# A change to a kernel

A Trainium2 kernel in raw Bass. Each change is traced through the code before it is run; then its result is given, and at the end why.

## The reference

~~~python
import numpy as np
import jax
import jax.numpy as jnp
def _softmax(x, axis=-1):
    return jax.nn.softmax(x, axis=axis)
def _gelu(x):
    return jax.nn.gelu(x, approximate=True)
def _silu(x):
    return jax.nn.silu(x)
def _sigmoid(x):
    return jax.nn.sigmoid(x)
def _layernorm(x, axis=-1, eps=1e-05):
    m = jnp.mean(x, axis=axis, keepdims=True)
    v = jnp.var(x, axis=axis, keepdims=True)
    return (x - m) / jnp.sqrt(v + eps)
def _scatter_add(tgt, idx, src, axis=0):
    return tgt.at[idx].add(src)
def _segment_sum(src, seg, n):
    return jax.ops.segment_sum(src, seg, n)
kernel_name = 'mk_flamingo_gated_d1_seqx_r4_55e778'
def setup_inputs(seed: int=0):
    np.random.seed(seed)
    _w = jnp.asarray
    def _rec_inputs():
        import jax
        import jax.numpy as jnp
        _rk = jax.random.key(seed)
        x = -0.000125 + 0.9999 * jax.random.normal(jax.random.fold_in(_rk, 1), (4, 512, 512), jnp.float32)
        _lenS = 512 - jax.random.randint(jax.random.fold_in(_rk, 7), (4,), 0, max(1, 512 // 4) + 1, jnp.int32)
        _lenS2 = 512 - jax.random.randint(jax.random.fold_in(_rk, 8), (4,), 0, max(1, 512 // 4) + 1, jnp.int32)
        itok_BxS_13_99985 = jax.random.randint(jax.random.fold_in(_rk, 11), (4, 512), 13, 99986, jnp.int32)
        _ctx_2048P = jax.random.normal(jax.random.fold_in(_rk, 12), (4, 16, 512), jnp.float32)
        _ctx_2048c = jax.random.dirichlet(jax.random.fold_in(_rk, 512), 0.3 * jnp.ones((16,), jnp.float32), (4, 512))
        _ctx_2048t = jnp.einsum('bsk,bkd->bsd', _ctx_2048c, _ctx_2048P)
        _ctx_2048t = _ctx_2048t * jax.lax.rsqrt(jnp.mean(jnp.square(_ctx_2048t)) + 1e-12) * 0.953939
        ctx_2048 = 6.82029e-06 + 0.0200006 * (_ctx_2048t + 0.3 * jax.random.normal(jax.random.fold_in(_rk, 612), (4, 512, 512), jnp.float32))
        _g = jax.random.normal(jax.random.fold_in(_rk, 9001), (2, 1), jnp.float32)
        _g = jnp.sign(_g) * jnp.maximum(jnp.abs(_g), 1.0) + (_g == 0) * 1.0
        g_xattn = _g[0]
        g_ffn = _g[1]
        return (x, itok_BxS_13_99985, ctx_2048, g_xattn, g_ffn)
    x, itok_BxS_13_99985, ctx_2048, g_xattn, g_ffn = _rec_inputs()
    def _L0_xattn_setup():
        import jax, jax.numpy as jnp
        import numpy as np
        B, S, D = (4, 1024, 512)
        E = 4
        F = 2048 // E
        VOCAB = 25000
        key = jax.random.key(seed)
        k1, k2, k3, k4, k5 = jax.random.split(key, 5)
        hidden_states = jax.random.normal(k1, (B, S, D), dtype=jnp.float32)
        token_ids = jax.random.randint(k2, (B, S), 0, VOCAB, dtype=jnp.int64)
        Wg = jax.random.normal(k3, (E, F, D), dtype=jnp.float32) * 0.02
        Wu = jax.random.normal(k4, (E, F, D), dtype=jnp.float32) * 0.02
        Wd = jax.random.normal(k5, (E, D, F), dtype=jnp.float32) * 0.02
        return {'hidden_states': hidden_states, 'token_ids': token_ids, 'Wg': Wg, 'Wu': Wu, 'Wd': Wd}
    _L0_xattn_all = _L0_xattn_setup()
    _L0_xattn_in = {k: v for k, v in _L0_xattn_all.items() if k in ()}
    del _L0_xattn_all
    def _L0_ffn_setup():
        import jax, jax.numpy as jnp
        import numpy as np
        HIDDEN = 512
        INTER = 1408
        B, S = (2, 512)
        def _ternary(key, shape):
            return jax.random.randint(key, shape, -1, 2).astype(jnp.float32)
        key = jax.random.key(seed)
        ks = jax.random.split(key, 7)
        x = jax.random.normal(ks[0], (B, S, HIDDEN), dtype=jnp.float32)
        gate_w = _ternary(ks[1], (INTER, HIDDEN))
        up_w = _ternary(ks[2], (INTER, HIDDEN))
        down_w = _ternary(ks[3], (HIDDEN, INTER))
        gate_s = jax.random.uniform(ks[4], (INTER,), minval=0.01, maxval=0.1, dtype=jnp.float32)
        up_s = jax.random.uniform(ks[5], (INTER,), minval=0.01, maxval=0.1, dtype=jnp.float32)
        down_s = jax.random.uniform(ks[6], (HIDDEN,), minval=0.01, maxval=0.1, dtype=jnp.float32)
        return {'x': x, 'gate_w': gate_w, 'up_w': up_w, 'down_w': down_w, 'gate_s': gate_s, 'up_s': up_s, 'down_s': down_s}
    _L0_ffn_all = _L0_ffn_setup()
    _L0_ffn_in = {k: v for k, v in _L0_ffn_all.items() if k in ('gate_w', 'up_w', 'down_w', 'gate_s', 'up_s', 'down_s')}
    del _L0_ffn_all
    return {'x': x, 'itok_BxS_13_99985': itok_BxS_13_99985, 'ctx_2048': ctx_2048, 'g_xattn': g_xattn, 'g_ffn': g_ffn, 'L0_ffn_gate_w': _L0_ffn_in['gate_w'], 'L0_ffn_up_w': _L0_ffn_in['up_w'], 'L0_ffn_down_w': _L0_ffn_in['down_w'], 'L0_ffn_gate_s': _L0_ffn_in['gate_s'], 'L0_ffn_up_s': _L0_ffn_in['up_s'], 'L0_ffn_down_s': _L0_ffn_in['down_s']}
def reference(x, itok_BxS_13_99985, ctx_2048, g_xattn, g_ffn, L0_ffn_gate_w, L0_ffn_up_w, L0_ffn_down_w, L0_ffn_gate_s, L0_ffn_up_s, L0_ffn_down_s):
    import jax
    import jax.numpy as jnp
    def _L0_xattn_ref(hidden_states, token_ids, Wg, Wu, Wd):
        import jax, jax.numpy as jnp
        import numpy as np
        B, S, D = (4, 1024, 512)
        E = 4
        F = 2048 // E
        VOCAB = 25000
        tokens_per_expert = VOCAB // E
        tid = jnp.clip(token_ids, 0, VOCAB - 1)
        expert_ids = jnp.minimum(tid // tokens_per_expert, E - 1)
        out = jnp.zeros_like(hidden_states)
        for e in range(E):
            g = jax.nn.silu(jnp.einsum('bsd,fd->bsf', hidden_states, Wg[e]))
            u = jnp.einsum('bsd,fd->bsf', hidden_states, Wu[e])
            y = jnp.einsum('bsf,df->bsd', g * u, Wd[e])
            out = jnp.where((expert_ids == e)[..., None], y, out)
        return out
    def _L0_ffn_ref(x, gate_w, up_w, down_w, gate_s, up_s, down_s):
        import jax, jax.numpy as jnp
        import numpy as np
        HIDDEN = 512
        INTER = 1408
        B, S = (2, 512)
        def _ternary(key, shape):
            return jax.random.randint(key, shape, -1, 2).astype(jnp.float32)
        b, s, h = x.shape
        xf = x.reshape(b * s, h)
        g = jnp.einsum('th,ih->ti', xf, gate_w) * gate_s
        u = jnp.einsum('th,ih->ti', xf, up_w) * up_s
        hdn = jax.nn.silu(g) * u
        out = jnp.einsum('ti,hi->th', hdn, down_w) * down_s
        return out.reshape(b, s, -1)
    x = x + jnp.tanh(g_xattn[0]) * _L0_xattn_ref(_layernorm(x, axis=-1), itok_BxS_13_99985, ctx_2048, ctx_2048, ctx_2048)
    x = x + jnp.tanh(g_ffn[0]) * _L0_ffn_ref(_layernorm(x, axis=-1), L0_ffn_gate_w, L0_ffn_up_w, L0_ffn_down_w, L0_ffn_gate_s, L0_ffn_up_s, L0_ffn_down_s)
    return x
_drawn_inputs = setup_inputs
def setup_inputs(seed=0):
    import zlib
    import numpy as np
    out = dict(_drawn_inputs(seed))
    spreads = {}
    factors = {}
    for name, (base, spread) in spreads.items():
        noise = np.random.default_rng([zlib.crc32(name.encode()), seed]).standard_normal(out[name].shape)
        drawn = base * np.exp(spread * noise) if base else spread * noise
        out[name] = jnp.asarray(drawn.astype(out[name].dtype))
    for name, factor in factors.items():
        out[name] = (out[name] * factor).astype(out[name].dtype)
    return out
~~~

## The kernel

This version passes the check below. Parts that the changes do not touch are left out, as marked.

~~~python
from contextlib import ExitStack
import concourse.bass as bass
from concourse import mybir
from concourse.bass import ds
F32 = mybir.dt.float32
F32R = mybir.dt.float32r
FP16 = mybir.dt.float16
I32 = mybir.dt.int32
U32 = mybir.dt.uint32
ALU = mybir.AluOpType
ACT = mybir.ActivationFunctionType
AX = mybir.AxisListType.X
P = 128
TOKENS = 2048
D = 512
KC = D // P
EXPERTS = 4
VOCAB = 25000
PER_EXPERT = VOCAB // EXPERTS
TILES = TOKENS // P
STEPS = TILES + EXPERTS - 1
CT = TOKENS // P
INTER = 1408
IC = INTER // P
BLOCK = 4
BLOCKS = TILES // BLOCK
PIECE = INTER // 2
PIECES = 2 * KC * 2
RING = 6
ROWS = 8
POOL_LO = 6
POOL_LO_LATE = 14
RAWS = 4
EPS = 1e-5
LO_BITS = (1 << 12) - 1
PASSES = [(0, 0), (1, 0), (0, 1)]
CTX_WORDS = EXPERTS * KC * 2 * D
XBUF_WORDS = BLOCK * 2 * D
PREP_AT = {5: 0, 6: 1, 7: 2, 8: 3}
def ring_slot(k):
    return (k + 4) % RING
def row_slot(b, t):
    return (RING + BLOCK * b + t) % ROWS
def down_slot(c):
    return 2 + (c + 3) % 4
def build(nc, x, ids, ctxT, g_x, g_f, guT, dwT, gate_s, up_s, down_s, out):
    scratch = nc.dram_tensor("x1_rows", [2 * TOKENS + STEPS * P, D], F32).ap()
# ... lines 48 to 51 left out
    with ExitStack() as ctx:
        def sb(name, shape, dt):
            return ctx.enter_context(nc.sbuf_tensor(name, shape, dt))
        def psum(name):
            return ctx.enter_context(nc.psum_tensor(name, [P, D], F32))
        def sem(name):
            return ctx.enter_context(nc.semaphore(name))
        work_base = (nc.sbuf_base + 31) // 32 * 32
        work = sb("work", [P, CTX_WORDS + XBUF_WORDS], F32R)
        wgu_base = nc.sbuf_base
        wgu = sb("wgu", [P, 2 * KC, 2, INTER], F32R)
        raw_base = nc.sbuf_base
        raw = sb("raw", [P, RAWS, PIECE], F32)
# ... lines 65 to 84 left out
        tiles = sb("tiles", [1, 2, STEPS], I32)
# ... lines 86 to 97 left out
        def rt(name, shape, dt):
            count = 1
            for n in shape[1:]:
                count *= n
            at = route_at[0]
            route_at[0] = (at + count * (2 if dt == FP16 else 4) + 31) // 32 * 32
            assert route_at[0] <= wgu_base + wgu_bytes - ctx_in_bytes
            return nc.alloc_sbuf_tensor_at(name, shape, dt, offset=at)
        ids_i = rt("ids_i", [P, CT], I32)
        ids_f = rt("ids_f", [P, CT], F32)
        at_least = rt("at_least", [P, EXPERTS + 1, CT], F32)
# ... lines 109 to 113 left out
        tri = rt("tri", [P, P], FP16)
        ones16 = rt("ones16", [P, P], FP16)
        before = rt("before", [P, 2, EXPERTS], F32)
        pad_i = rt("pad_i", [P, EXPERTS], I32)
        pad = rt("pad", [P, EXPERTS], F32)
        pad_end = rt("pad_end", [P, EXPERTS], F32)
        end = rt("end", [P, EXPERTS], F32)
        small = [rt(f"small{n}", [P, EXPERTS], F32) for n in range(6)]
# ... lines 122 to 124 left out
        rank = rt("rank", [P, CT], F32)
        place_i = rt("place_i", [P, 2, CT], I32)
        low_i = rt("low_i", [P, 2, CT], I32)
        high_i = rt("high_i", [P, 2, CT], I32)
        low = rt("low", [P, 2, CT], F32)
        high = rt("high", [P, 2, CT], F32)
        iota_p = rt("iota_p", [P, P], F32)
        token = rt("token", [P, CT], F32)
        dump = rt("dump", [P, STEPS], F32)
        tile_at = rt("tile_at", [1, STEPS], F32)
        is_low = [rt(f"is_low{n}", [P, CT, P], FP16) for n in range(2)]
        is_high = rt("is_high", [P, CT, 3, STEPS], FP16)
        is_high2 = rt("is_high2", [P, CT, TILES], FP16)
        table = rt("table", [P, 3, STEPS], F32)
        empty = rt("empty", [P, 2, STEPS], F32)
        owner = rt("owner", [1, 4, STEPS], F32)
        bank = [psum(f"bank{n}") for n in range(8)]
        z_ps, y_ps, g_ps, u_ps = bank[0], bank[1], bank[0], bank[1]
        acc_ps = bank[2:6]
        xt_ps, ht_ps = bank[6], bank[7]
        def hslot(c):
            return hp[2 if c == IC - 1 else c % 2]
        def xbuf(b):
            base = CTX_WORDS - XBUF_WORDS * (b % 2)
            return work[:, ds(base, XBUF_WORDS)]
        def xpart(b, u, s):
            base = CTX_WORDS - XBUF_WORDS * (b % 2)
            return work[:, ds(base + (2 * u + s) * D, D)]
        def hpart(s, last=False):
            if last:
                return hp[0][:, s, :]
            return work[:, CTX_WORDS + (2 + s) * D:CTX_WORDS + (3 + s) * D]
        def ctx_w(e, c, s):
            return work[:, ds(e * (KC * 2 * D) + (c * 2 + s) * D, D)]
        def down_w(c, s):
            return work[:, (c * 2 + s) * D:(c * 2 + s + 1) * D]
        names = """ids_in small_in consts route_pe route_sb route_step tables_ready
            piece_landed piece_hi piece_lo down_hi down_lo x_landed stored rows_a rows_b
            bn_parts bn_mv var_ready rstd_ready xn_ready xt_done xhi_ready xlo_ready
            z_done y_done silu_ready h_ready ht_done hhi_ready hlo_ready u_done d_done rows_ready
            scaled gates_ready dsb_ready ctx_hi ctx_lo out_stored index_now held
            check_landed bits_done sums_done loose_step loose_ready loose_counted flag_ready
            acc_done oidx_ready table_loaded""".split()
        S = {n: sem(n) for n in names}
# ... lines 169 to 171 left out
        def hold(eng):
            eng.sem_inc(S["held"])
        def ctx_lo(eng, n):
            eng.wait_ge(S["ctx_hi"], n + 1)
            eng.tensor_tensor(ctx_w(n // KC, n % KC, 1), ctx_in[:, n // KC, n % KC, :],
                              ctx_w(n // KC, n % KC, 0).bitcast(F32), ALU.subtract)\
               .then_inc(S["ctx_lo"], 1)
        block = ctx.enter_context(nc.Block())
        @block.sync
        def _(sp):
            sp.dma_start(ids_i[:, :], ids).then_inc(S["ids_in"], 16)
            for e in range(EXPERTS):
                sp.dma_start(ctx_in[:, e], ctx_v[e]).then_inc(ctx_landed[e], 16)
            for s, src in enumerate((gate_s, up_s)):
                sp.dma_start(gs[:, s, :], src).then_inc(S["small_in"], 16)
            sp.wait_ge(S["table_loaded"], 1)
            for s, src in enumerate((g_x, g_f)):
                sp.dma_start(gg[:, s:s + 1], src.partition_broadcast(P)).then_inc(S["small_in"], 16)
            sp.dma_start(dsb[:, :], down_s.partition_broadcast(P)).then_inc(S["small_in"], 16)
            def piece_at(q):
                return sp.snap(q % RAWS), sp.snap(q // 2), sp.snap(q % 2), sp.snap(q - RAWS + 1), sp.snap(16 * q)
            def piece(at, row, half_):
                sp.dma_start(raw[:, ds(at, 1), :], gu_v[:, ds(row, 1), ds(half_, 1), :])\
                  .then_inc(S["piece_landed"], 16)
            for q in range(RAWS):
                if q:
                    sp.wait_ge(S["piece_landed"], 16 * q)
                piece(q % RAWS, q // 2, q % 2)
            def check_row(c):
                sp.dma_start(checked[:, ds(c % 2, 1), :], dw_v[ds(c, 1)].bitcast(I32)
                             .rearrange("c p h -> p c h")).then_inc(S["check_landed"], 16)
            check_row(0)
            sp.wait_ge(S["check_landed"], 16)
            check_row(1)
            def next_piece(q):
                *at, split, all_before = piece_at(q)
                sp.wait_ge(S["piece_landed"], all_before)
                hold(sp)
                sp.wait_ge(S["piece_lo"], split)
                hold(sp)
                piece(*at)
            with sp.Fori(RAWS, RAWS + IC - 2) as q:
                next_piece(q)
                c, c_before, c_checked = sp.snap(q - 2), sp.snap(16 * (q - 2)), sp.snap(q - 2)
                sp.wait_ge(S["check_landed"], c_before)
                hold(sp)
# ... lines 218 to 222 left out
            def load_rows(b):
                for half_, landed in enumerate((S["rows_a"], S["rows_b"])):
                    t = BLOCK * b + 2 * half_
                    at = row_slot(b, 2 * half_)
                    sp.dma_start(rows[:, at:at + 2, :], x1_v[:, t:t + 2, :]).then_inc(landed, 16)
                    if b == 0 and half_ == 0:
                        sp.wait_ge(S["stored"], 16 * 16)
            sp.wait_ge(S["stored"], 16 * (BLOCK + EXPERTS - 1))
            load_rows(0)
            for c in range(IC):
                if c < 4:
                    sp.wait_ge(S["stored"], 16 * (TILES + c))
                else:
                    sp.wait_ge(S["down_lo"], c - 3)
                sp.dma_start(rows[:, down_slot(c), :], dw_v[c]).then_inc(down_landed[c % 4], 16)
# ... lines 238 to 246 left out
        def _(pool):
            pool.memset(half[:, :], -0.5).then_inc(S["consts"], 1)
            pool.memset(ident[:, :], 0.0).then_inc(S["consts"], 1)
            pool.memset(ones16[:, :], 1.0).then_inc(S["consts"], 1)
            pool.wait_ge(S["consts"], 3)
            pool.affine_select(out=ident[:, :], in_=ident[:, :], compare_op=ALU.not_equal, fill=1.0,
                               base=0, pattern=[[-1, P]], channel_multiplier=1).then_inc(S["consts"], 1)
            pool.affine_select(out=tri[:, :], in_=ones16[:, :], compare_op=ALU.is_gt, fill=0.0,
                               base=0, pattern=[[1, P]], channel_multiplier=-1).then_inc(S["consts"], 1)
            exact = dict(allow_small_or_imprecise_dtypes=True)
            pool.iota(iota_p[:, :], pattern=[[1, P]], base=0, channel_multiplier=0, **exact)\
                .then_inc(S["consts"], 1)
            pool.iota(token[:, :], pattern=[[1, CT]], base=0, channel_multiplier=CT, **exact)\
                .then_inc(S["consts"], 1)
            pool.iota(dump[:, :], pattern=[[P, STEPS]], base=TOKENS, channel_multiplier=1, **exact)\
                .then_inc(S["consts"], 1)
            pool.iota(tile_at[:, :], pattern=[[P, STEPS]], base=0, channel_multiplier=0, **exact)\
                .then_inc(S["consts"], 1)
            pool.wait_ge(S["consts"], 9)
            def gather(at, index):
                pool.indirect_dma_start(
                    rows[:, at, :], None, x, bass.IndirectOffsetOnAxis(ap=index, axis=0))\
                    .then_inc(S["x_landed"], 16)
            def store(at, index):
                pool.indirect_dma_start(
                    scratch, bass.IndirectOffsetOnAxis(ap=index, axis=0), rows[:, at, :], None)\
                    .then_inc(S["stored"], 16)
            def inverse_std(m):
                pool.wait_ge(S["var_ready"], m + 1)
                pool.tensor_tensor(rstd[:, 0:1], ve[:, 0:1], half[:, :], ALU.pow)\
                    .then_inc(S["rstd_ready"], 1)
            def first_inverse_std(t):
                pool.wait_ge(S["var_ready"], STEPS + t + 2)
                pool.tensor_tensor(rstd[:, 1 + t:3 + t], ve[:, 1 + t:3 + t],
                                   half[:, :].to_broadcast([P, 2]), ALU.pow).then_inc(S["rstd_ready"], 2)
            pool.memset(low_bits, 0).then_inc(S["bits_done"], 1)
            for n in range(POOL_LO):
                ctx_lo(pool, n)
            pool.wait_ge(S["tables_ready"], 1)
            for k in range(5):
                if k:
                    pool.wait_ge(S["x_landed"], 16 * k)
                gather(ring_slot(k), gidx[:, k:k + 1])
                if k == 2:
                    for n in range(POOL_LO_LATE, EXPERTS * KC):
                        ctx_lo(pool, n)
                if k in (1, 2):
                    inverse_std(k - 1)
            inverse_std(2)
            inverse_std(3)
            pool.wait_ge(S["x_landed"], 16 * 5)
            gather(ring_slot(5), gidx[:, 5:6])
            pool.wait_ge(S["tables_ready"], 2)
            pool.wait_ge(S["rows_ready"], 1)
            store(ring_slot(0), sidx[:, 0:1])
            with pool.Fori(0, 2) as i:
                for j in range(RING):
                    k = 2 + RING * i + j
                    inverse_std(k + 2)
                    pool.wait_ge(S["x_landed"], 16 * (k + 4))
                    pool.tensor_copy(inow[:, 0:1], gidx[:, ds(k + 4, 1)]).then_inc(S["index_now"], 1)
                    pool.wait_ge(S["stored"], 16 * (k - 1))
# ... lines 309 to 315 left out
            for k in range(14, STEPS + 1):
                if k + 2 < STEPS:
                    inverse_std(k + 2)
                elif k < STEPS:
                    first_inverse_std(2 * (k + 2 - STEPS))
                if k + 4 < STEPS:
                    pool.wait_ge(S["stored"], 16 * (k - 1))
                    pool.wait_ge(S["x_landed"], 16 * (k + 4))
                    gather(ring_slot(k + 4), gidx[:, k + 4:k + 5])
                pool.wait_ge(S["stored"], 16 * (k - 1))
# ... lines 326 to 328 left out
            for b in range(BLOCKS):
# ... lines 330 to 332 left out
                for u in range(BLOCK):
# ... lines 334 to 341 left out
                    pool.indirect_dma_start(
                        out, bass.IndirectOffsetOnAxis(ap=oidx[:, BLOCK * b + t:BLOCK * b + t + 1], axis=0),
                        rows[:, row_slot(b, t), :], None).then_inc(done, 16)
        @block.scalar
        def _(act):
            act.wait_ge(S["consts"], 1)
            act.activation(gg[:, 0:1], half[:, :], ACT.Silu).then_inc(S["table_loaded"], 1)
            for e in range(EXPERTS):
# ... lines 350 to 354 left out
            def x_hi(m, b, u, turned=xt_ps):
                act.wait_ge(S["xt_done"], m + 1)
                act.activation(xpart(b, u, 0), turned[:, :], ACT.Copy).then_inc(S["xhi_ready"], 1)
            def h_hi(k, last=False):
                act.wait_ge(S["ht_done"], k + 1)
                act.activation(hpart(0, last), ht_ps[:, :], ACT.Copy).then_inc(S["hhi_ready"], 1)
            def silu(k):
                act.wait_ge(S["z_done"], k + 1)
                act.activation(sh[:, :], z_ps[:, :], ACT.Silu).then_inc(S["silu_ready"], 1)
            def piece_hi(q):
                act.wait_ge(S["piece_landed"], 16 * (q + 1))
                act.activation(wgu[:, ds(q // 2, 1), 0, ds(q % 2 * PIECE, PIECE)],
                               raw[:, ds(q % RAWS, 1), :], ACT.Copy).then_inc(S["piece_hi"], 1)
            def piece_sum(q):
                act.wait_ge(S["piece_lo"], q + 1)
                act.activation(junk[:, :], wgu[:, ds(q // 2, 1), 1, ds(q % 2 * PIECE, PIECE)].bitcast(F32),
                               ACT.Abs, accum_out=lo_sums[:, ds(q, 1)]).then_inc(S["sums_done"], 1)
# ... lines 372 to 387 left out
            x_hi(21, 0, 0, bank[4])
            act.wait_ge(S["y_done"], STEPS - 1)
            x_hi(22, 0, 1, bank[5])
            h_hi(18, last=True)
            def down_hi(c):
                act.wait_ge(down_landed[c % 4], 16 * (c // 4 + 1))
                act.activation(down_w(c, 0), rows[:, down_slot(c), :], ACT.Copy).then_inc(S["down_hi"], 1)
            def chunk(b, c):
                n = STEPS + IC * b + c
                act.wait_ge(S["z_done"], n + 1)
                act.wait_ge(S["hlo_ready"], n)
                act.activation(sh[:, :], g_ps[:, :], ACT.Silu, scale=gs[:, 0, c:c + 1])\
                   .then_inc(S["silu_ready"], 1)
                act.wait_ge(S["h_ready"], n + 1)
                act.activation(hslot(c)[:, 0, :], sh[:, :], ACT.Copy).then_inc(S["hhi_ready"], 1)
            def mlp_block(b, first=False, last=False):
                for c in range(IC):
                    chunk(b, c)
                    if first:
                        for d in range(3 * c, min(3 * c + 3, IC)):
                            down_hi(d)
                    if c - 1 in PREP_AT and not last:
                        t = PREP_AT[c - 1]
                        x_hi(STEPS + BLOCK * (b + 1) + t, b + 1, (t + 2) % BLOCK)
# ... lines 412 to 416 left out
        def _(dve):
            steps = [0]
            def then(ins):
                steps[0] += 1
                ins.then_inc(S["route_step"], 1)
                dve.wait_ge(S["route_step"], steps[0])
# ... lines 423 to 433 left out
            dve.tensor_tensor_scan(seen[:, :, :].rearrange("p e c -> p (e c)"), ones_f[:, :],
                                   of[:, :, :].rearrange("p e c -> p (e c)"), 0.0, ALU.mult, ALU.add)
            then(dve.tensor_reduce(here[:, :], of[:, :, :], AX, ALU.add))
            dve.tensor_copy(here16[:, :], here[:, :]).then_inc(S["route_sb"], 1)
            dve.wait_ge(S["route_pe"], 1)
            then(dve.tensor_copy(before[:, :, :].rearrange("p a e -> p (a e)"), bank[2][:, 0:2 * EXPERTS]))
            then(dve.tensor_scalar(pad_i[:, :], before[:, 1, :], float(P - 1), None, ALU.add))
            then(dve.tensor_scalar(pad_i[:, :], pad_i[:, :], -P, None, ALU.bitwise_and))
            then(dve.tensor_copy(pad[:, :], pad_i[:, :]))
            dve.tensor_tensor_scan(pad_end[:, :], ones_f[:, 0:EXPERTS], pad[:, :], 0.0, ALU.mult, ALU.add)
            then(dve.tensor_tensor_scan(end[:, :], ones_f[:, 0:EXPERTS], before[:, 1, :], 0.0,
                                        ALU.mult, ALU.add))
            pad_start, start, offset, prior, first, gap = small
            dve.tensor_tensor(pad_start[:, :], pad_end[:, :], pad[:, :], ALU.subtract)
            dve.tensor_tensor(start[:, :], end[:, :], before[:, 1, :], ALU.subtract)
            then(dve.tensor_tensor(prior[:, :], seen[:, :, CT - 1], here[:, :], ALU.subtract))
            dve.tensor_tensor(gap[:, :], pad_start[:, :], start[:, :], ALU.subtract)
            then(dve.tensor_tensor(offset[:, :], before[:, 0, :], pad_start[:, :], ALU.add))
            then(dve.scalar_tensor_tensor(out=first[:, :], in0=offset[:, :], scalar=-1.0,
                                          in1=prior[:, :], op0=ALU.add, op1=ALU.subtract))
            def by_token(a):
                return a[:, :].unsqueeze(2).to_broadcast([P, EXPERTS, CT])
            then(dve.tensor_tensor(pos[0][:, :, :], seen[:, :, :], by_token(first), ALU.add))
            dve.tensor_tensor(pos[1][:, :, :], pos[0][:, :, :], of[:, :, :], ALU.mult)
            then(dve.tensor_tensor(pos[2][:, :, :], of[:, :, :], by_token(gap), ALU.mult))
            dve.tensor_reduce(slot[:, :], pos[1][:, :, :].rearrange("p e c -> p c e"), AX, ALU.add)
            then(dve.tensor_reduce(shift[:, :], pos[2][:, :, :].rearrange("p e c -> p c e"), AX, ALU.add))
            dve.tensor_copy(place_i[:, 0, :], slot[:, :])
            then(dve.tensor_tensor(rank[:, :], slot[:, :], shift[:, :], ALU.subtract))
            then(dve.tensor_copy(place_i[:, 1, :], rank[:, :]))
            dve.tensor_scalar(low_i[:, :, :], place_i[:, :, :], P - 1, None, ALU.bitwise_and)
            then(dve.tensor_scalar(high_i[:, :, :], place_i[:, :, :], 7, None, ALU.logical_shift_right))
            dve.tensor_copy(low[:, :, :], low_i[:, :, :])
            then(dve.tensor_copy(high[:, :, :], high_i[:, :, :]))
            dve.wait_ge(S["consts"], 9)
            def per(a, n):
                return a.unsqueeze(2).to_broadcast([P, CT, n])
            def across(n):
                return iota_p[:, 0:n].unsqueeze(1).to_broadcast([P, CT, n])
            then(dve.tensor_tensor(is_high[:, :, 0, :], per(high[:, 0, :], STEPS), across(STEPS),
                                   ALU.is_equal))
            dve.tensor_tensor(is_high[:, :, 1, :], is_high[:, :, 0, :], per(token[:, :], STEPS), ALU.mult)
            dve.tensor_tensor(is_high[:, :, 2, :], is_high[:, :, 0, :], per(rank[:, :], STEPS), ALU.mult)
            for c in (slice(0, CT // 2), slice(CT // 2, CT)):
                dve.tensor_tensor(is_low[0][:, c, :], per(low[:, 0, :], P)[:, c, :], across(P)[:, c, :],
                                  ALU.is_equal).then_inc(S["route_sb"], 1)
            dve.tensor_scalar(owner[:, 0, :], tile_at[:, :], pad_end[0:1, 0:1], None, ALU.is_ge)
            then(dve.tensor_scalar(owner[:, 1, :], tile_at[:, :], pad_end[0:1, 1:2], None, ALU.is_ge))
            then(dve.tensor_tensor(owner[:, 0, :], owner[:, 0, :], owner[:, 1, :], ALU.add))
            then(dve.scalar_tensor_tensor(out=owner[:, 2, :], in0=tile_at[:, :],
                                          scalar=pad_end[0:1, 2:3], in1=owner[:, 0, :],
                                          op0=ALU.is_ge, op1=ALU.add))
            then(dve.tensor_scalar(owner[:, 3, :], tile_at[:, :], pad_end[0:1, 3:4], None, ALU.is_ge))
            dve.tensor_copy(tiles[:, :, :], owner[:, 2:4, :])
            dve.wait_ge(S["route_pe"], 2)
            dve.tensor_copy(gidx[:, :], bank[3][:, STEPS:2 * STEPS]).then_inc(S["tables_ready"], 1)
            then(dve.tensor_copy(table[:, :, :].rearrange("p a k -> p (a k)"), bank[3][:, 0:3 * STEPS]))
            then(dve.tensor_scalar(empty[:, 0, :], table[:, 0, :], -1.0, 1.0, ALU.mult, ALU.add))
            then(dve.tensor_tensor(empty[:, 1, :], empty[:, 0, :], dump[:, :], ALU.mult))
            dve.tensor_tensor(sidx[:, :], empty[:, 1, :], table[:, 2, :], ALU.add)\
               .then_inc(S["tables_ready"], 1)
            dve.tensor_tensor(is_low[1][:, :, :], per(low[:, 1, :], P), across(P), ALU.is_equal)
            then(dve.tensor_tensor(is_high2[:, :, :], per(high[:, 1, :], TILES), across(TILES),
                                   ALU.is_equal))
            dve.tensor_tensor(is_high2[:, :, :], is_high2[:, :, :], per(token[:, :], TILES), ALU.mult)\
               .then_inc(S["route_sb"], 1)
            def stats(m, at):
                dve.bn_stats(bn[:, 0, :], rows[:, ds(at, 1), :]).then_inc(S["bn_parts"], 1)
                dve.wait_ge(S["bn_parts"], m + 1)
                hold(dve)
                dve.bn_aggr(mv[:, 0, :], bn[:, 0, :]).then_inc(S["bn_mv"], 1)
                dve.wait_ge(S["bn_mv"], m + 1)
                dve.tensor_scalar(ve[:, 0:1], mv[:, 0, 1:2], EPS, None, ALU.add)\
                   .then_inc(S["var_ready"], 1)
            def norm(m, at):
                dve.wait_ge(S["rstd_ready"], m + 1)
                dve.wait_ge(S["xt_done"], m) if not isinstance(m, int) or m else None
                dve.tensor_scalar(xn[:, :], rows[:, ds(at, 1), :], mv[:, 0, 0:1], rstd[:, 0:1],
                                  ALU.subtract, ALU.mult).then_inc(S["xn_ready"], 1)
            def first_stats(t):
                m = STEPS + t
                for i in range(2):
                    dve.bn_stats(bn[:, i, :], rows[:, row_slot(0, t + i), :]).then_inc(S["bn_parts"], 1)
                for i in range(2):
                    dve.wait_ge(S["bn_parts"], m + i + 1)
                    dve.bn_aggr(mv[:, 1 + t + i, :], bn[:, i, :]).then_inc(S["bn_mv"], 1)
                dve.wait_ge(S["bn_mv"], m + 2)
                dve.tensor_scalar(ve[:, 1 + t:3 + t], mv[:, 1 + t:3 + t, 1], EPS, None, ALU.add)\
                   .then_inc(S["var_ready"], 2)
            def first_norm(t):
                m = STEPS + t
                dve.wait_ge(S["rstd_ready"], m + 1)
                if t:
                    dve.wait_ge(S["xt_done"], m - 1)
                dve.tensor_scalar((tmp, xn)[t % 2][:, :], rows[:, row_slot(0, t), :],
                                  mv[:, 1 + t, 0:1], rstd[:, 1 + t:2 + t],
                                  ALU.subtract, ALU.mult).then_inc(S["xn_ready"], 1)
            def x_lo(m, b, u, turned=xt_ps):
                dve.wait_ge(S["xhi_ready"], m + 1)
                dve.tensor_tensor(xpart(b, u, 1), turned[:, :], xpart(b, u, 0).bitcast(F32), ALU.subtract)\
                   .then_inc(S["xlo_ready"], 1)
            def landed(k):
                dve.wait_ge(S["x_landed"], 16 * (k + 1))
            def hidden(k):
                dve.wait_ge(S["silu_ready"], k + 1)
                dve.tensor_tensor(sh[:, :], z_ps[:, :], sh[:, :], ALU.mult).then_inc(S["h_ready"], 1)
            def h_lo(k, last=False):
                dve.wait_ge(S["hhi_ready"], k + 1)
                dve.tensor_tensor(hpart(1, last), ht_ps[:, :], hpart(0, last).bitcast(F32), ALU.subtract)\
                   .then_inc(S["hlo_ready"], 1)
            def update(k):
                at = ring_slot(k)
                dve.wait_ge(S["y_done"], k + 1)
                dve.scalar_tensor_tensor(out=rows[:, ds(at, 1), :], in0=y_ps[:, :].unsqueeze(1),
                                         scalar=tg[:, 0:1], in1=rows[:, ds(at, 1), :],
                                         op0=ALU.mult, op1=ALU.add).then_inc(S["rows_ready"], 1)
            def piece_lo(q):
                dve.wait_ge(S["piece_hi"], q + 1)
                at = ds(q % 2 * PIECE, PIECE)
                dve.tensor_tensor(wgu[:, ds(q // 2, 1), 1, at], raw[:, ds(q % RAWS, 1), :],
                                  wgu[:, ds(q // 2, 1), 0, at].bitcast(F32), ALU.subtract)\
                   .then_inc(S["piece_lo"], 1)
            def check(c):
                dve.wait_ge(S["check_landed"], 16 * (c + 1))
                dve.wait_ge(S["bits_done"], c + 1)
                dve.scalar_tensor_tensor(out=low_bits.unsqueeze(1), in0=checked[:, ds(c % 2, 1), :],
                                         scalar=LO_BITS, in1=low_bits.unsqueeze(1),
                                         op0=ALU.bitwise_and, op1=ALU.bitwise_or)\
                   .then_inc(S["bits_done"], 1)
            def step(k):
                h_lo(k - 1)
                norm(k + 1, ring_slot(k + 1))
                landed(k + 2)
                stats(k + 2, ring_slot(k + 2))
                piece_lo(k - 1)
                hidden(k)
                x_lo(k + 1, 0, 0)
                update(k - 1)
            dve.wait_ge(S["ctx_lo"], POOL_LO)
            landed(0)
            stats(0, ring_slot(0))
            ctx_lo(dve, 6)
            norm(0, ring_slot(0))
            ctx_lo(dve, 7)
            ctx_lo(dve, 8)
            x_lo(0, 0, 0)
            ctx_lo(dve, 9)
            ctx_lo(dve, 10)
            landed(1)
            stats(1, ring_slot(1))
            ctx_lo(dve, 11)
            norm(1, ring_slot(1))
            ctx_lo(dve, 12)
            ctx_lo(dve, 13)
            hidden(0)
            x_lo(1, 0, 0)
            landed(2)
            stats(2, ring_slot(2))
            with dve.Fori(1, IC + 1) as k:
                step(k)
                check(k - 1)
            dve.wait_ge(S["gates_ready"], 1)
            dve.tensor_scalar(dsb[:, :], dsb[:, :], tg[:, 1:2], None, ALU.mult).then_inc(S["dsb_ready"], 1)
            dve.wait_ge(S["route_pe"], 3)
            dve.tensor_copy(oidx[:, :], bank[4][:, 0:TILES]).then_inc(S["oidx_ready"], 1)
            dve.wait_ge(S["bits_done"], IC + 1)
            dve.tensor_reduce(loose[:, 1:2], low_bits, AX, ALU.max).then_inc(S["loose_step"], 1)
            with dve.Fori(IC + 1, PIECES + 1) as k:
                step(k)
            h_lo(16)
# ... lines 604 to 610 left out
            first_norm(1)
            dve.wait_ge(S["sums_done"], PIECES)
            dve.tensor_reduce(loose[:, 0:1], lo_sums[:, :], AX, ALU.add).then_inc(S["loose_step"], 1)
            update(16)
            dve.wait_ge(S["loose_step"], 2)
# ... lines 616 to 636 left out
            def down_lo(c):
                dve.wait_ge(S["down_hi"], c + 1)
                dve.tensor_tensor(down_w(c, 1), rows[:, down_slot(c), :], down_w(c, 0).bitcast(F32),
                                  ALU.subtract).then_inc(S["down_lo"], 1)
            def chunk(b, c):
                n = STEPS + IC * b + c
                dve.wait_ge(S["silu_ready"], n + 1)
                dve.wait_ge(S["u_done"], n - STEPS + 1)
                dve.scalar_tensor_tensor(out=sh[:, :], in0=u_ps[:, :], scalar=gs[:, 1, c:c + 1],
                                         in1=sh[:, :], op0=ALU.mult, op1=ALU.mult)\
                   .then_inc(S["h_ready"], 1)
                dve.wait_ge(S["hhi_ready"], n + 1)
                dve.tensor_tensor(hslot(c)[:, 1, :], sh[:, :],
                                  hslot(c)[:, 0, :].bitcast(F32), ALU.subtract)\
                   .then_inc(S["hlo_ready"], 1)
            def prepare(b, t):
                m = STEPS + BLOCK * b + t
                at = row_slot(b, t)
                if t == 0:
                    dve.wait_ge(S["rows_a"], 16 * (b + 1))
                if t == 2:
                    dve.wait_ge(S["rows_b"], 16 * (b + 1))
                stats(m, at)
                norm(m, at)
            def scale(b, u):
                n = BLOCK * b + u
                buf = (tmp, xn)[u % 2]
                dve.wait_ge(S["acc_done"], n + 1)
                if u >= 2:
                    dve.wait_ge(S["rows_ready"], STEPS + n - 1)
                dve.tensor_tensor(buf[:, :].unsqueeze(1), acc_ps[u][:, :].unsqueeze(1),
                                  dsb[:, :].unsqueeze(1), ALU.mult).then_inc(S["scaled"], 1)
            def add(b, u):
                at = row_slot(b, (u + 2) % BLOCK)
                dve.wait_ge(S["scaled"], BLOCK * (b + 1) + u + 1)
                dve.tensor_tensor(rows[:, ds(at, 1), :], rows[:, ds(at, 1), :],
                                  (tmp, xn)[u % 2][:, :].unsqueeze(1), ALU.add)\
                   .then_inc(S["rows_ready"], 1)
            def finish(b):
                dve.wait_ge(S["rows_ready"], STEPS + BLOCK * b)
                for u in range(0, BLOCK, 2):
                    scale(b, u)
                    scale(b, u + 1)
                    add(b, u)
                    add(b, u + 1)
# ... lines 682 to 693 left out
                    if c in PREP_AT and not last:
                        if PREP_AT[c] == 0:
                            dve.wait_ge(S["rows_ready"], STEPS + BLOCK * b)
                        prepare(b + 1, PREP_AT[c])
            dve.sem_inc(S["scaled"], BLOCK)
            mlp_block(0, first=True)
            with dve.Fori(1, BLOCKS - 1) as b:
                mlp_block(b)
            mlp_block(BLOCKS - 1, last=True)
            finish(BLOCKS - 1)
        @block.tensor
        def _(pe):
            pe.wait_ge(S["consts"], 9)
            pe.wait_ge(S["route_sb"], 1)
            pe.matmul(bank[2][:, 0:EXPERTS], tri[:, :], here16[:, :], start=True, stop=True)
            pe.matmul(bank[2][:, EXPERTS:2 * EXPERTS], ones16[:, :], here16[:, :], start=True, stop=True)\
              .then_inc(S["route_pe"], 1)
            for c in range(CT):
                if c % (CT // 2) == 0:
                    pe.wait_ge(S["route_sb"], 2 + c // (CT // 2))
                mm = pe.matmul(bank[3][:, 0:3 * STEPS], is_low[0][:, c, :],
                               is_high[:, c, :, :].rearrange("p a k -> p (a k)"),
                               start=c == 0, stop=c == CT - 1)
            mm.then_inc(S["route_pe"], 1)
            def first_turn_x(t):
                pe.wait_ge(S["xn_ready"], STEPS + t + 1)
                for c in range(KC):
                    mm = pe.transpose(bank[2 + t][:, c * P:(c + 1) * P],
                                      (tmp, xn)[t % 2][:, c * P:(c + 1) * P], ident[:, :])
                mm.then_inc(S["xt_done"], 1)
            def turn_x(m):
                pe.wait_ge(S["xn_ready"], m + 1)
                if not isinstance(m, int) or m:
                    pe.wait_ge(S["xlo_ready"], m)
                for c in range(KC):
                    mm = pe.transpose(xt_ps[:, c * P:(c + 1) * P], xn[:, c * P:(c + 1) * P], ident[:, :])
                mm.then_inc(S["xt_done"], 1)
            def expert_product(out_ps, part, e):
                last = len(PASSES) * KC - 1
                for n in range(last + 1):
                    (s, w), c = PASSES[n // KC], n % KC
                    mm = pe.matmul(out_ps[:, :], part(s)[:, c * P:(c + 1) * P], ctx_w(e, c, w),
                                   start=n == 0, stop=n == last)
                return mm
            def expert(k):
                return pe.value_load(tiles[0:1, 0, ds(k, 1)], min_val=0, max_val=EXPERTS - 1)
            def first_product(k, e=None):
                e = expert(k) if e is None else e
                expert_product(z_ps, lambda s: xpart(0, 0, s), e).then_inc(S["z_done"], 1)
            def turn_h(k):
                pe.wait_ge(S["h_ready"], k + 1)
                for c in range(KC):
                    mm = pe.transpose(ht_ps[:, c * P:(c + 1) * P], sh[:, c * P:(c + 1) * P], ident[:, :])
                mm.then_inc(S["ht_done"], 1)
            def second_product(k, tiles_done=1):
                expert_product(y_ps, lambda s: hpart(s, last=isinstance(k, int) and k == STEPS - 1),
                               expert(k)).then_inc(S["y_done"], tiles_done)
            def before_first(k):
                pe.wait_ge(S["xlo_ready"], k + 1)
            def before_second(k):
                pe.wait_ge(S["hlo_ready"], k + 1)
                if not isinstance(k, int) or k:
                    pe.wait_ge(S["rows_ready"], k)
            pe.wait_ge(S["route_sb"], 4)
            for c in range(CT):
                mm = pe.matmul(bank[4][:, 0:TILES], is_low[1][:, c, :], is_high2[:, c, :],
                               start=c == 0, stop=c == CT - 1)
            mm.then_inc(S["route_pe"], 1)
            pe.wait_ge(S["tables_ready"], 1)
            e_0 = expert(0)
            pe.wait_ge(S["ctx_lo"], pe.snap(KC * e_0 + KC))
            hold(pe)
            turn_x(0)
            before_first(0)
            first_product(0, e_0)
            turn_x(1)
            turn_h(0)
            pe.wait_ge(S["ctx_lo"], EXPERTS * KC)
            with pe.Fori(1, PIECES + 1) as k:
                before_first(k)
                first_product(k)
                turn_x(k + 1)
                before_second(k - 1)
                second_product(k - 1)
                turn_h(k)
            before_first(17)
            first_product(17)
            turn_x(18)
            before_second(16)
            second_product(16)
            turn_h(17)
            first_turn_x(0)
            first_turn_x(1)
            before_first(18)
            def last_tiles(empty):
                if empty:
                    pe.sem_inc(S["z_done"], 1)
                else:
                    first_product(18)
                before_second(17)
                pe.wait_ge(S["loose_ready"], 1)
                pe.matmul(ht_ps[0:1, 0:1], loose[:, 3:4], half[:, :], start=True, stop=True)\
                  .then_inc(S["loose_counted"], 1)
                second_product(17, 2 if empty else 1)
                first_turn_x(2)
                first_turn_x(3)
                pe.wait_ge(S["flag_ready"], 1)
                turn_h(18)
                if not empty:
                    before_second(18)
                    second_product(18)
            no_18 = pe.value_load(tiles[0:1, 1, STEPS - 1:STEPS], min_val=0, max_val=1)
            with pe.If(no_18 > 0):
                last_tiles(empty=True)
            with pe.Else():
                last_tiles(empty=False)
            def inner_product(out_ps, b, row, c, passes):
                last = len(passes) * KC - 1
                for n in range(last + 1):
                    (w, s), h = passes[n // KC], n % KC
                    moving = xbuf(b).rearrange("p (u s h j) -> p s h u j", u=BLOCK, s=2, h=KC)[:, s, h]
                    mm = pe.matmul(out_ps[:, :], wgu[:, row + h, w, c * P:(c + 1) * P], moving,
                                   start=n == 0, stop=n == last)
                return mm
            def down_product(b, c, passes):
                pe.wait_ge(S["hlo_ready"], STEPS + IC * b + c + 1)
                pe.wait_ge(S["down_lo"], c + 1)
                for u in range(BLOCK):
                    if c == 0:
                        pe.wait_ge(S["scaled"], BLOCK * b + u + 1)
                    for n, (w, s) in enumerate(passes):
                        mm = pe.matmul(acc_ps[u][:, :], hslot(c)[:, s, u * P:(u + 1) * P],
                                       down_w(c, w), start=c == 0 and n == 0,
                                       stop=c == IC - 1 and n == len(passes) - 1)
                    if c == IC - 1:
                        mm.then_inc(S["acc_done"], 1)
            def second_mlp(passes):
                with pe.Fori(0, BLOCKS) as b:
                    pe.wait_ge(S["xlo_ready"], STEPS + BLOCK * (b + 1))
                    for c in range(IC):
# ... lines 834 to 838 left out
                        pe.wait_ge(S["h_ready"], n)
                        inner_product(u_ps, b, KC, c, passes).then_inc(S["u_done"], 1)
                        if c - 1 in PREP_AT:
                            with pe.If(b < BLOCKS - 1):
# ... lines 843 to 855 left out
def kernel(x, itok_BxS_13_99985, ctx_2048, g_xattn, g_ffn, L0_ffn_gate_w, L0_ffn_up_w,
# ... lines 857 to 875 left out
    args = [nc.dram_tensor(n, a.shape, mybir.dt.from_np(a.dtype), kind="ExternalInput").ap()
            for n, a in arrays.items()]
    out = nc.dram_tensor("out", (TOKENS, D), F32, kind="ExternalOutput").ap()
# ... lines 879 to 882 left out
~~~

## The check

Each version is built for the chip and then run in the instruction-level simulator with its race detector on. The run must end, and the outputs must be finite and agree with the reference within bounds. A version can fail by a data race, a semaphore race, a deadlock, NaN or inf, wrong values, a read of memory that it has not written, or a refusal by the build. The simulator fills memory that was never written with NaN and refuses most reads of bytes that still belong to an earlier tile.

## Change 1, to the kernel above

~~~diff
--- before.py
+++ after.py
@@ -28,8 +28,10 @@
 PIECES = 2 * KC * 2
 RING = 6
 ROWS = 8
-POOL_LO = 6
+POOL_LO = 5
+POOL_LO_NEXT = 7
 POOL_LO_LATE = 14
+PACKED = 15
 RAWS = 4
 EPS = 1e-5
 LO_BITS = (1 << 12) - 1
@@ -138,6 +140,9 @@
         table = rt("table", [P, 3, STEPS], F32)
         empty = rt("empty", [P, 2, STEPS], F32)
         owner = rt("owner", [1, 4, STEPS], F32)
+        shifts = rt("shifts", [1, PACKED], I32)
+        shifted = rt("shifted", [1, 2, PACKED], I32)
+        packed = rt("packed", [1, 2], I32)
         bank = [psum(f"bank{n}") for n in range(8)]
         z_ps, y_ps, g_ps, u_ps = bank[0], bank[1], bank[0], bank[1]
         acc_ps = bank[2:6]
@@ -182,6 +187,7 @@
             sp.dma_start(ids_i[:, :], ids).then_inc(S["ids_in"], 16)
             for e in range(EXPERTS):
                 sp.dma_start(ctx_in[:, e], ctx_v[e]).then_inc(ctx_landed[e], 16)
+            sp.wait_ge(S["x_landed"], 16)
             for s, src in enumerate((gate_s, up_s)):
                 sp.dma_start(gs[:, s, :], src).then_inc(S["small_in"], 16)
             sp.wait_ge(S["table_loaded"], 1)
@@ -262,7 +268,9 @@
                 .then_inc(S["consts"], 1)
             pool.iota(tile_at[:, :], pattern=[[P, STEPS]], base=0, channel_multiplier=0, **exact)\
                 .then_inc(S["consts"], 1)
-            pool.wait_ge(S["consts"], 9)
+            pool.iota(shifts[:, :], pattern=[[2, PACKED]], base=0, channel_multiplier=0)\
+                .then_inc(S["consts"], 1)
+            pool.wait_ge(S["consts"], 10)
             def gather(at, index):
                 pool.indirect_dma_start(
                     rows[:, at, :], None, x, bass.IndirectOffsetOnAxis(ap=index, axis=0))\
@@ -287,11 +295,14 @@
                 if k:
                     pool.wait_ge(S["x_landed"], 16 * k)
                 gather(ring_slot(k), gidx[:, k:k + 1])
+                if k == 0:
+                    for n in range(POOL_LO, POOL_LO_NEXT):
+                        ctx_lo(pool, n)
+                    inverse_std(0)
                 if k == 2:
                     for n in range(POOL_LO_LATE, EXPERTS * KC):
                         ctx_lo(pool, n)
-                if k in (1, 2):
-                    inverse_std(k - 1)
+                    inverse_std(1)
             inverse_std(2)
             inverse_std(3)
             pool.wait_ge(S["x_landed"], 16 * 5)
@@ -465,7 +476,7 @@
             then(dve.tensor_scalar(high_i[:, :, :], place_i[:, :, :], 7, None, ALU.logical_shift_right))
             dve.tensor_copy(low[:, :, :], low_i[:, :, :])
             then(dve.tensor_copy(high[:, :, :], high_i[:, :, :]))
-            dve.wait_ge(S["consts"], 9)
+            dve.wait_ge(S["consts"], 10)
             def per(a, n):
                 return a.unsqueeze(2).to_broadcast([P, CT, n])
             def across(n):
@@ -483,14 +494,19 @@
             then(dve.scalar_tensor_tensor(out=owner[:, 2, :], in0=tile_at[:, :],
                                           scalar=pad_end[0:1, 2:3], in1=owner[:, 0, :],
                                           op0=ALU.is_ge, op1=ALU.add))
-            then(dve.tensor_scalar(owner[:, 3, :], tile_at[:, :], pad_end[0:1, 3:4], None, ALU.is_ge))
-            dve.tensor_copy(tiles[:, :, :], owner[:, 2:4, :])
             dve.wait_ge(S["route_pe"], 2)
             dve.tensor_copy(gidx[:, :], bank[3][:, STEPS:2 * STEPS]).then_inc(S["tables_ready"], 1)
+            dve.tensor_scalar(owner[:, 3, :], tile_at[:, :], pad_end[0:1, 3:4], None, ALU.is_ge)
             then(dve.tensor_copy(table[:, :, :].rearrange("p a k -> p (a k)"), bank[3][:, 0:3 * STEPS]))
+            dve.tensor_copy(tiles[:, :, :], owner[:, 2:4, :])
             then(dve.tensor_scalar(empty[:, 0, :], table[:, 0, :], -1.0, 1.0, ALU.mult, ALU.add))
+            for i in range(2):
+                dve.tensor_tensor(shifted[:, i, :], tiles[:, 0, 1 - i:1 - i + PACKED], shifts[:, :],
+                                  ALU.logical_shift_left)
             then(dve.tensor_tensor(empty[:, 1, :], empty[:, 0, :], dump[:, :], ALU.mult))
             dve.tensor_tensor(sidx[:, :], empty[:, 1, :], table[:, 2, :], ALU.add)\
+               .then_inc(S["tables_ready"], 1)
+            dve.tensor_reduce(packed[:, :], shifted[:, :, :], AX, ALU.bitwise_xor)\
                .then_inc(S["tables_ready"], 1)
             dve.tensor_tensor(is_low[1][:, :, :], per(low[:, 1, :], P), across(P), ALU.is_equal)
             then(dve.tensor_tensor(is_high2[:, :, :], per(high[:, 1, :], TILES), across(TILES),
@@ -569,10 +585,9 @@
                 hidden(k)
                 x_lo(k + 1, 0, 0)
                 update(k - 1)
-            dve.wait_ge(S["ctx_lo"], POOL_LO)
             landed(0)
             stats(0, ring_slot(0))
-            ctx_lo(dve, 6)
+            dve.wait_ge(S["ctx_lo"], POOL_LO_NEXT)
             norm(0, ring_slot(0))
             ctx_lo(dve, 7)
             ctx_lo(dve, 8)
@@ -703,6 +718,10 @@
             finish(BLOCKS - 1)
         @block.tensor
         def _(pe):
+            def keep_warm(count):
+                for _ in range(count):
+                    pe.matmul(bank[5][:, :], ones16[:, :],
+                              is_low[1][:, 0:KC, :].rearrange("p c j -> p (c j)"), start=True, stop=True)
             pe.wait_ge(S["consts"], 9)
             pe.wait_ge(S["route_sb"], 1)
             pe.matmul(bank[2][:, 0:EXPERTS], tri[:, :], here16[:, :], start=True, stop=True)
@@ -745,9 +764,9 @@
                 for c in range(KC):
                     mm = pe.transpose(ht_ps[:, c * P:(c + 1) * P], sh[:, c * P:(c + 1) * P], ident[:, :])
                 mm.then_inc(S["ht_done"], 1)
-            def second_product(k, tiles_done=1):
+            def second_product(k, tiles_done=1, e=None):
                 expert_product(y_ps, lambda s: hpart(s, last=isinstance(k, int) and k == STEPS - 1),
-                               expert(k)).then_inc(S["y_done"], tiles_done)
+                               expert(k) if e is None else e).then_inc(S["y_done"], tiles_done)
             def before_first(k):
                 pe.wait_ge(S["xlo_ready"], k + 1)
             def before_second(k):
@@ -759,23 +778,35 @@
                 mm = pe.matmul(bank[4][:, 0:TILES], is_low[1][:, c, :], is_high2[:, c, :],
                                start=c == 0, stop=c == CT - 1)
             mm.then_inc(S["route_pe"], 1)
-            pe.wait_ge(S["tables_ready"], 1)
+            keep_warm(4)
+            pe.wait_ge(S["tables_ready"], 3)
             e_0 = expert(0)
-            pe.wait_ge(S["ctx_lo"], pe.snap(KC * e_0 + KC))
+            e_0_split = pe.snap(KC * e_0 + KC)
+            turn_x(0)
+            keep_warm(3)
+            before_first(0)
+            pe.wait_ge(S["ctx_lo"], e_0_split)
             hold(pe)
-            turn_x(0)
-            before_first(0)
             first_product(0, e_0)
             turn_x(1)
+            keep_warm(2)
             turn_h(0)
+            keep_warm(2)
             pe.wait_ge(S["ctx_lo"], EXPERTS * KC)
-            with pe.Fori(1, PIECES + 1) as k:
+            these, ones_before = (pe.value_load(packed[0:1, i:i + 1], min_val=0, max_val=4 ** PACKED - 1)
+                                  for i in range(2))
+            def expert_step(k, e=None, e_before=None):
                 before_first(k)
-                first_product(k)
+                first_product(k, e)
                 turn_x(k + 1)
                 before_second(k - 1)
-                second_product(k - 1)
+                second_product(k - 1, e=e_before)
                 turn_h(k)
+            with pe.Fori(1, PACKED + 1) as k:
+                by = pe.snap(2 * (k - 1))
+                expert_step(k, *(pe.snap((word >> by) & (EXPERTS - 1), min_val=0, max_val=EXPERTS - 1)
+                                 for word in (these, ones_before)))
+            expert_step(PACKED + 1)
             before_first(17)
             first_product(17)
             turn_x(18)
~~~

### Trace

1. Hunks in order.
 - Constants: `POOL_LO` 6→5, new `POOL_LO_NEXT = 7`, `PACKED = 15`.
 - Three overlay tensors: `shifts`, `shifted`, `packed`.
 - SP waits `x_landed` 16 before the gate scale loads.
 - Pool: a tenth `consts` increment; `ctx_lo` 5 and 6 and `inverse_std(0)` move after gather 0; `inverse_std(1)` stays at k=2.
 - DVE waits `consts` 10; `owner[3]` and `tiles` move later; shifts and an xor reduce follow, with a third `tables_ready`.
 - DVE drops its `ctx_lo` 6 and waits for 7 before `norm(0)`.
 - PE: `keep_warm` writes bank 5 from `ones16` and `is_low[1]`; it waits `tables_ready` 3; the split wait moves; the loop uses packed experts for k=1..15, with step 16 unrolled.

2. `consts` count: three memsets, ident, tri, iota_p, token, dump and tile_at make 9, and `shifts` makes 10. PE still waits for 9, all of them Pool increments issued ahead of the tenth. PE does not read `shifts`. The iota pattern `[[2, 15]]` into I32 gives 0,2,..,28, which matches the shape [1,15].

3. Is `owner[3]` ready for `tiles`? It is written, then `then(... table ...)` increments and waits. The copy to `tiles` follows, then `then(... empty[:, 0] ...)`, then the two shifts, then `then(... empty[:, 1] ...)`, then sidx and the reduce. Each dependent read has a waited later DVE instruction between it and its writer, so the strict FIFO queue plus that wait covers it. `sidx` is the second `tables_ready` increment, so Pool's wait for 2 still means sidx.

4. Packed values. For i=0 the slice is tiles[1:16], shifted by 2j, so word 0 holds expert(k) at bit 2(k-1) for k=1..15. For i=1 the slice is tiles[0:15], which gives expert(k-1). Trip k=1: by=0, experts 1 and 0. Trip 8: by=14. Trip 15: by=28, and 3<<28 stays below 4**15. The Trainium skill says xor and logical shifts are exact on the 32-bit lane, and disjoint bits make xor equal to or. `expert_step(16)` uses `expert(16)` and `expert(15)` from `tiles`, and then the code continues with 17. The trips match the old range.

5. Does the first part deadlock? Pool does `ctx_lo` 0..4, waits `tables_ready` 1, gathers 0, does `ctx_lo` 5 and 6, then waits var_ready 1. DVE `stats(0)` needs only x_landed 16, so it supplies var_ready 1. DVE then waits for ctx_lo 7, which Pool has issued before its own wait. At k=2 Pool does 14 and 15 and then `inverse_std(1)`; DVE `stats(1)` follows `norm(0)`, which needs rstd 1, already supplied. No cycle.

6. Semaphore `ctx_lo`: the wait for 7 can be met only by Pool's 0..6, because 14 and 15 come later on Pool and DVE adds none before it. PE's split wait is 4 for expert 0, which about 6% of 2048 ids reach, so tile 0 is expert 0. The value 4 comes from Pool's first four. The total is 7 + 7 + 2 = 16.

7. SP's wait on x_landed 16: gather 0 depends on ids, consts, the context splits and the tables. The ctx_in loads are issued before this wait. The scale loads do not feed any printed step ahead of gather 0. The ACT lines 350 to 354 are left out, so a small_in wait there cannot be excluded, but nothing printed shows one.

8. Bank 5 in `keep_warm`: 4 KC chunks of 128 give N=512, one bank, fp16 operands. Its next use is the turn by `first_turn_x(3)`, on PE itself, so order on that engine holds. There is no other reader before that. `is_low[1]` was complete at route_sb 4.

9. Who rewrites the bytes that `keep_warm` reads? The rt buffers lie in wgu's bytes: the assert bounds them by `wgu_base + wgu_bytes - ctx_in_bytes`, and a start at wgu_base is assumed here. Ahead of ones16 come ids_i 64, ids_f 64 and at_least 320, making 448, then five left-out lines. The names used suggest of, seen, ones_f (256 each), here, here16 (32 each), perhaps pos (768). That puts tri near 1280 or 2048, and ones16 ends at about 1792 or 2560. `piece_hi(0)` writes `wgu[:, row 0, 0, 0:704]`, bytes 0 to 2816. On that assumption ones16 lies inside piece 0's high half.

10. What holds `piece_hi(0)` back? It waits `piece_landed` 16 itself, a DMA that PE does not order. PE issues turn_x(0), keep_warm(3), first_product(0), turn_x(1), keep_warm(2), turn_h(0), keep_warm(2). The final pair comes after `ht_done` 1, and no PE increment follows it until `first_product(1)` raises z_done to 2. Before the change the last ones16 read preceded route_pe 1, so any ACT wait on xt_done covered it.

11. ACT's order is in the left-out lines 372 to 387. DVE's `step(1)` runs `h_lo(0)`, `norm(2)`, stats, `piece_lo(0)`, `hidden(1)`. `piece_lo(0)` needs piece_hi 1 and precedes `hidden(1)`, which needs silu(1). An ACT order mirroring that is h_hi(0), piece_hi(0), silu(1). Then piece_hi(0) is behind only ht_done 1, which turn_h(0) posts ahead of the last two keep_warm matmuls. An ACT write of ones16 and a PE read of ones16 would be unordered. An order with piece_hi(0) after silu(1) or x_hi(2) would close it. That order would delay `hidden(1)` behind the piece.

12. `is_low[1]` chunks 0 to 3: by the same sum, on the same assumption, they begin near byte 8600, inside the low half of piece 1. `piece_lo(1)` would write them in step 2, after hidden(1), which waited for z_done 2 through ACT, so these reads are closed. `packed` would lie near byte 16000, inside the high half of piece 3. It is loaded to registers before the loop, and piece 3 comes several trips later, so it closes too.

13. Space: the growth is 64 + 128 + 32 bytes in an overlay used to about 16 KB, so the assert likely holds.

14. Weighing: packing, counts and the reordered Pool work all hold. The open fault is `keep_warm(2)` after `turn_h(0)` reading `ones16` while ACT's first piece copy may write those bytes, with no semaphore between them on the likely ACT order. Values would stay right because bank 5 is discarded, so it would show as a data race. The forecast is a race, tempered by the unseen ACT lines.

Verdict before the run: it fails with a data race (chance of passing: 38 in 100).

### Result

The version passed the check.

## Why change 1 passed

A near version gave wrong values:

~~~text
output 0 (4, 512, 512): relative error 1.136e-01 (under 2e-2 is asked for); farthest at (3, 457, 73): 0.5593332648277283 for -2.369691848754883
~~~

From that version to this one (the hunks that bear on the fault; 4 others are left out):

~~~diff
--- before.py
+++ after.py
@@ -29,6 +29,8 @@
 RING = 6
 ROWS = 8
-POOL_LO = 6
+POOL_LO = 5
+POOL_LO_NEXT = 7
 POOL_LO_LATE = 14
+PACKED = 15
 RAWS = 4
 EPS = 1e-5
@@ -139,4 +141,7 @@
         empty = rt("empty", [P, 2, STEPS], F32)
         owner = rt("owner", [1, 4, STEPS], F32)
+        shifts = rt("shifts", [1, PACKED], I32)
+        shifted = rt("shifted", [1, 2, PACKED], I32)
+        packed = rt("packed", [1, 2], I32)
         bank = [psum(f"bank{n}") for n in range(8)]
         z_ps, y_ps, g_ps, u_ps = bank[0], bank[1], bank[0], bank[1]
@@ -263,5 +269,7 @@
             pool.iota(tile_at[:, :], pattern=[[P, STEPS]], base=0, channel_multiplier=0, **exact)\
                 .then_inc(S["consts"], 1)
-            pool.wait_ge(S["consts"], 9)
+            pool.iota(shifts[:, :], pattern=[[2, PACKED]], base=0, channel_multiplier=0)\
+                .then_inc(S["consts"], 1)
+            pool.wait_ge(S["consts"], 10)
             def gather(at, index):
                 pool.indirect_dma_start(
@@ -484,12 +495,17 @@
                                           scalar=pad_end[0:1, 2:3], in1=owner[:, 0, :],
                                           op0=ALU.is_ge, op1=ALU.add))
-            then(dve.tensor_scalar(owner[:, 3, :], tile_at[:, :], pad_end[0:1, 3:4], None, ALU.is_ge))
-            dve.tensor_copy(tiles[:, :, :], owner[:, 2:4, :])
             dve.wait_ge(S["route_pe"], 2)
             dve.tensor_copy(gidx[:, :], bank[3][:, STEPS:2 * STEPS]).then_inc(S["tables_ready"], 1)
+            dve.tensor_scalar(owner[:, 3, :], tile_at[:, :], pad_end[0:1, 3:4], None, ALU.is_ge)
             then(dve.tensor_copy(table[:, :, :].rearrange("p a k -> p (a k)"), bank[3][:, 0:3 * STEPS]))
+            dve.tensor_copy(tiles[:, :, :], owner[:, 2:4, :])
             then(dve.tensor_scalar(empty[:, 0, :], table[:, 0, :], -1.0, 1.0, ALU.mult, ALU.add))
+            for i in range(2):
+                dve.tensor_tensor(shifted[:, i, :], tiles[:, 0, 1 - i:1 - i + PACKED], shifts[:, :],
+                                  ALU.logical_shift_left)
             then(dve.tensor_tensor(empty[:, 1, :], empty[:, 0, :], dump[:, :], ALU.mult))
             dve.tensor_tensor(sidx[:, :], empty[:, 1, :], table[:, 2, :], ALU.add)\
+               .then_inc(S["tables_ready"], 1)
+            dve.tensor_reduce(packed[:, :], shifted[:, :, :], AX, ALU.bitwise_xor)\
                .then_inc(S["tables_ready"], 1)
             dve.tensor_tensor(is_low[1][:, :, :], per(low[:, 1, :], P), across(P), ALU.is_equal)
@@ -765,5 +780,5 @@
             mm.then_inc(S["route_pe"], 1)
             keep_warm(4)
-            pe.wait_ge(S["tables_ready"], 1)
+            pe.wait_ge(S["tables_ready"], 3)
             e_0 = expert(0)
             e_0_split = pe.snap(KC * e_0 + KC)
@@ -779,14 +794,18 @@
             keep_warm(2)
             pe.wait_ge(S["ctx_lo"], EXPERTS * KC)
-            w0 = pe.value_load(tiles[0:1, 0, 1:2], min_val=0, max_val=2**31-1)
-            w1 = pe.value_load(tiles[0:1, 0, 2:3], min_val=0, max_val=2**31-1)
-            with pe.Fori(1, PIECES + 1) as k:
+            these, ones_before = (pe.value_load(packed[0:1, i:i + 1], min_val=0, max_val=4 ** PACKED - 1)
+                                  for i in range(2))
+            def expert_step(k, e=None, e_before=None):
                 before_first(k)
-                by = pe.snap(2 * (k - 1))
-                first_product(k, pe.snap((w1 >> by) & 3, min_val=0, max_val=3))
+                first_product(k, e)
                 turn_x(k + 1)
                 before_second(k - 1)
-                second_product(k - 1, e=pe.snap((w0 >> by) & 3, min_val=0, max_val=3))
+                second_product(k - 1, e=e_before)
                 turn_h(k)
+            with pe.Fori(1, PACKED + 1) as k:
+                by = pe.snap(2 * (k - 1))
+                expert_step(k, *(pe.snap((word >> by) & (EXPERTS - 1), min_val=0, max_val=EXPERTS - 1)
+                                 for word in (these, ones_before)))
+            expert_step(PACKED + 1)
             before_first(17)
             first_product(17)
~~~

The riskiest place is the expert number used for loop trips 1 to 16. `ctx_w(e, c, w)` accepts any value from 0 to 3, so a wrong one is finite and raises nothing. The code keeps it right in three lines. `shifted` is built from `tiles[:, 0, 1 - i:1 - i + PACKED]` and `shifts` (0, 2, ..., 28). The xor reduce puts expert(k) in word 0 and expert(k-1) in word 1, both at bit 2(k-1). `(word >> by) & (EXPERTS - 1)` reads them back, and trip 16 uses `expert_step(PACKED + 1)`. `tiles` is now copied after the first `tables_ready` increment, and `pe.wait_ge(S["tables_ready"], 3)` covers that copy.

The near version had the same shift and mask but loaded single entries, `tiles[0:1, 0, 2:3]` and `tiles[0:1, 0, 1:2]`. At k=1 it takes expert(2) and expert(1) where 1 and 0 are due. From k=2 the shift is at least 2 and the value at most 3, so both become 0. The ids run from 13 to 99985 and clip at 24999, so most tokens belong to expert 3, yet most tiles used expert 0. That fits the finite relative error 1.136e-01. The deciding rule is the code's own arithmetic. The skill states that DVE logical shifts and xor are exact on 32 bits.

On a chip. No chip run of this version is shown, and a pass in the simulator leaves that open.

The trace in hindsight. Step 4 checked the packing correctly, and steps 3, 5 and 6 hold. Steps 9 and 14 went wrong. Step 10 is true as written: no PE increment follows the last `keep_warm(2)` until `first_product(1)`. Step 11 then supplied an ACT order, "h_hi(0), piece_hi(0), silu(1)", that no printed line gives. It dismissed the safe order because it "would delay `hidden(1)` behind the piece". Yet `step(k)` already issues `piece_lo(k - 1)` before `hidden(k)`, so that delay exists in either order. With `silu(1)` first, its wait for `z_done` 2 needs `first_product(1)`, which PE issues after the last warm matmul; its `xlo_ready` 2 comes from `x_lo(1, 0, 0)` before the loop, so no cycle arises. That order would close the hazard; whether it is the real one is not printed. Step 9's addresses also assumed the overlay's start and the sizes of left-out buffers, and step 12's sums rest on the same assumption. The named race was not reported for the passing version, whose check includes the race detector. No run shows whether an order or the overlay's start clears it.

To carry over. When per-tile indices are packed into a word, decode the first, second and last trips against the data actually loaded and the field width. Do not rest a race forecast on an instruction order guessed for an engine when another order without a cycle would close it.
